# A change to a kernel

A Trainium2 kernel in raw Bass. Each change is traced through the code before it is run; then its result is given, and at the end why.

## The inputs

From the reference program:

~~~python
kernel_name = 'mk_cond_seq_d2_seqx_r2_1227d1'
~~~

The reference program's inputs, by name, type and shape:

~~~text
x: float32 [16, 512, 512]
condB_t: float32 [16]
itok_B_0_7: int32 [16]
L0_cond_W1: float32 [128, 512]
L0_cond_b1: float32 [512]
L0_cond_W2: float32 [512, 512]
L0_cond_b2: float32 [512]
L0_cond_Wsc: float32 [512, 512]
L0_cond_bsc: float32 [512]
L0_cond_Wsh: float32 [512, 512]
L0_cond_bsh: float32 [512]
L0_cond_gamma: float32 [512, 512]
L0_cond_beta: float32 [512, 512]
L0_cond_W_in: float32 [512, 512]
L0_cond_b_in: float32 [512]
L0_cond_W_out: float32 [512, 512]
L0_cond_b_out: float32 [512]
L1_cond_Wi: float32 [8, 512, 2048]
L1_cond_bi: float32 [8, 2048]
L1_cond_Wo: float32 [8, 2048, 512]
L1_cond_bo: float32 [8, 512]
L1_cond_gamma: float32 [8, 512]
L1_cond_beta: float32 [8, 512]
~~~

## The kernel

This version passes the check below. Parts that the changes do not touch are left out, as marked.

~~~python
from contextlib import ExitStack
import numpy as np
import concourse.bass as bass
from concourse import mybir
P = 128
F32 = mybir.dt.float32
F32R = mybir.dt.float32r
I32 = mybir.dt.int32
ACT = mybir.ActivationFunctionType
ALU = mybir.AluOpType
AXIS_X = mybir.AxisListType.X
B, S, D = 16, 512, 512
EMB = 128
EXPERTS, HID = 8, 2048
DC = D // P
ST = S // P
HT = HID // P
STEPS = B * HT
FIRST_PAIR = 2
LAG = 2
LAST = 5
EPS_A = 1e-5
EPS_B = 1e-12
# ... lines 24 to 27 left out
ROUND = float(3 << 22)
PI_BELOW = 3.1415925
X_STATS, X_TOTALS, X_CENTRE, X_AFFINE, X_SILU, X_SPLIT, W_IN = range(7)
A_TOTALS, A_CENTRE, A_AFFINE, A_SILU, A_SPLIT, W_OUT, BO = range(7, 14)
STAGE_AT = {X_STATS: (-3,), X_TOTALS: (-1,), X_CENTRE: (-1,), X_AFFINE: (0,), X_SILU: (0,),
# ... lines 33 to 39 left out
STATS_FIRST = 1
BO_FIRST = 1
R_EVAC, R_STATS, R_CENTRE, R_OUT = 2, 6, 11, 12
TURN_AT = {2: (0, 1), 3: (1, 6), 4: (6, 11), 5: (11, 16)}
TURN_AT_0 = {2: (0, 3), 5: (3, 5), 7: (5, 9), 8: (9, 13), 9: (13, 16)}
BLOCK = 32
QUADS = [(h, s) for h in range(P // BLOCK) for s in range(P // BLOCK)]
def turn_of(b, which):
    return 2 * b + which
def splits_before(turn):
    return (DC - 1) * min(turn, 2) + DC * max(turn - 2, 0)
def splits_of(b, which, c):
    return splits_before(turn_of(b, which)) + (c if b == 0 else c + 1)
def block_a_due(k, stage):
    for b in range(1, B):
        for m, at in enumerate((STAGE_AT_1 if b == 1 else STAGE_AT)[stage]):
            if k == HT * (b - 1) + at:
                yield b, m
def last_norm_due(k, at):
    b, rest = divmod(k - at, HT)
    if rest == 0 and 0 <= b - 1 < B - 1:
        yield b - 1
def const_columns():
    half = EMB // 2
    step = np.float32(-np.log(10000.0) / (half - 1))
    freq = np.exp((np.arange(half, dtype=np.float32) * step).astype(np.float64)).astype(np.float32)
    turns = np.repeat(np.float32([0.0, 0.25]), half)
    radians = np.repeat(np.float32([0.0, np.pi / 2]), half)
    return np.stack([np.concatenate([freq, freq]), turns, radians], axis=1).astype(np.float32)
def build(nc, xT, itok, head, W1, W2, cond_w, bias_rows, affine, W_in, W_out,
          expert_w, expert_bi, expert_rows, mv_dram, y):
    ctx = ExitStack()
    with ctx:
        def sb(name, shape, dt=F32):
            return ctx.enter_context(nc.sbuf_tensor(name, shape, dt))
        def ps(name):
            return ctx.enter_context(nc.psum_tensor(name, [P, 512], F32))
        def sem(name):
            return ctx.enter_context(nc.semaphore(name))
        affine_sb = sb("affine_sb", [P, DC, 2, S])
# ... lines 80 to 82 left out
        work = sb("work", [P, DC, S])
# ... lines 84 to 87 left out
        NSTAGE = 3
        stage = sb("stage", [P, NSTAGE, 2, 2, 512])
        NWI, NWO = 2, 3
# ... lines 91 to 95 left out
        NG = 3
        g_hi = sb("g_hi", [P, NG, S], F32R)
        g_lo = sb("g_lo", [P, NG, S], F32R)
        EXTRA = STEPS - LAST + NG
        def of_k(ring, slots, extra, part):
            def at(k):
                if k < EXTRA:
                    return ring[:, k % slots, :]
                return extra[:, 2 * (k - EXTRA) + part, :]
            return at
# ... lines 106 to 119 left out
        cond_sb = sb("cond_sb", [P, DC, 2, BLOCK])
        bn = sb("bn", [P, DC, 6])
        mean_less = sb("mean_less", [P, DC])
        mv = sb("mv", [P, 2, 2])
        mv_all = sb("mv_all", [P, 2, P, 2])
        mean_bn = sb("mean_bn", [P, 2, 6])
        mean_all = sb("mean_all", [P, 4, 2])
        var_sum = sb("var_sum", [P, 2])
        var_part = sb("var_part", [P, 2])
        rstd_all = sb("rstd", [P, 4])
        minus_half = sb("minus_half", [P, ST])
        average = sb("average", [P, P])
        dev = sb("dev", [P, 2, 2])
        bn_r = sb("bn_r", [P, ST, 6])
        mv_r = sb("mv_r", [P, ST, 2])
        ve_r = sb("ve_r", [P, ST])
        rstd_r = sb("rstd_r", [P, ST])
        w1_raw = g_sb[:, 0, :]
        t_sb, cc, small_sb = head_sb[:, 0:B], head_sb[:, B:B + 3], head_sb[:, B + 3:]
        b_in = small_sb[:, BIN:BIN + DC]
        w2_raw = stage[:, 0].rearrange("p a b n -> p (a b) n")
        def cond_raw(m):
            return stage[:, 1 + m // 2, m % 2].rearrange("p h (c n) -> p (h c) n", n=2 * P)
        b2_row, bcond_row = (x_sb[1][0:1, a:b, :].rearrange("p c n -> p (c n)") for a, b in ((0, 1), (1, 3)))
        ones = rows[0:1, 0, :]
        w_raw = [r_sb, x2_turned]
        out_acc = [ps(f"out_acc{n}") for n in range(ST)]
        hid_ps = [ps(f"hid_ps{n}") for n in range(2)]
        blk_ps = [ps(f"blk_ps{n}") for n in range(2)]
# ... lines 149 to 154 left out
        ld_w_in = [sem(f"ld_w_in{c}") for c in range(DC)]
        ld_w_out = sem("ld_w_out")
# ... lines 157 to 165 left out
        s_m1turn = sem("s_m1turn")
        s_pad, s_ones = sem("s_pad"), sem("s_ones")
        s_zero, s_average = sem("s_zero"), sem("s_average")
        s_whi, s_wlo = sem("s_whi"), [sem("s_wlo0"), sem("s_wlo1")]
        s_wlopool = sem("s_wlopool")
        s_avg = sem("s_avg")
        s_dev, s_mean0, s_sq, s_var0 = sem("s_dev"), sem("s_mean0"), sem("s_sq"), sem("s_var0")
        s_half = sem("s_half")
        s_bn, s_bnbias = sem("s_bn"), sem("s_bnbias")
        s_mv = sem("s_mv")
        st_mv = sem("st_mv")
        ld_mv = sem("ld_mv")
        s_mean_bn, s_var_sum = sem("s_mean_bn"), sem("s_var_sum")
        s_mean = sem("s_mean")
        s_ve, s_ve2 = sem("s_ve"), sem("s_ve2")
        s_stat = sem("s_stat")
        s_cen, s_aff = sem("s_cen"), sem("s_aff")
        s_silu, s_hhi = sem("s_silu"), sem("s_hhi")
        s_hlo = sem("s_hlo")
        s_blk = sem("s_blk")
# ... lines 186 to 196 left out
        s_r, s_rbn, s_rmv, s_rcen, s_rout = (sem(f"s_r{n}") for n in ("", "bn", "mv", "cen", "out"))
        s_rve, s_rstd = sem("s_rve"), sem("s_rstd")
        ticks = range(STEPS + LAG)
        def mean_var(b, which):
            return mean_all[:, 2 * (b % 2) + which, :]
        def mean(b, which):
            return mean_var(b, which)[:, 0:1]
        def rstd(b, which):
            return rstd_all[:, 2 * (b % 2) + which:2 * (b % 2) + which + 1]
        def block_bank(b, which, m):
            if b:
                return blk_ps[m % 2]
            return cond_bank[m] if which else out_acc[m]
        cond_bank = hid_ps + blk_ps
        stat_bank = [out_acc[0], blk_ps[1]]
        m1_bank, m2_bank = out_acc[2], out_acc[3]
        def half(t, h):
            return t[:, h * (DC // 2):(h + 1) * (DC // 2), :].rearrange("p c n -> p (c n)")
        block = ctx.enter_context(nc.Block())
        @block.sync
        def _(sp):
            def load(dst, src, done):
                sp.dma_start(dst, src).then_inc(done, 16)
            def load_cond(c):
                load(cond_raw(c).rearrange("p c n -> p (c n)"), cond_w[c], ld_cond[c])
            def load_affine(c):
                load(affine_sb[:, c], affine[c].rearrange("a p n -> p a n"), ld_affine[c])
            def load_w_in(c):
                load(w_raw[0][:, c, :], W_in[c * P:(c + 1) * P, :], ld_w_in[c])
# ... lines 226 to 244 left out
            def load_x(b):
                if b >= 2:
                    sp.wait_ge(s_turn, len(QUADS) * (b - 1))
                else:
                    sp.wait_ge(s_blk, DC)
                load(x_sb[b % 2][:, :, :], xT[b].rearrange("(c p) n -> p c n", p=P), ld_x[b % 2])
            def load_pair(p, expert):
                slot = p % NSTAGE
                if p < NSTAGE:
                    if p:
                        sp.wait_ge(s_mmcond, 2 * p)
                    else:
                        sp.wait_ge(s_mm2, 1)
                else:
                    sp.wait_ge(s_wolo, 2 * (p - NSTAGE) + 2)
                src = expert_w[bass.ds(expert, 1), p % (HT // 2)].rearrange("e p n -> p (e n)")
                sp.dma_start(stage[:, slot].rearrange("p a b n -> p (a b n)"), src) \
                  .then_inc(ld_stage[slot], 16)
            def load_bi(b, expert):
                if b >= 2:
                    sp.wait_ge(s_ghi, HT * (b - 1))
                    sp.wait_ge(s_bo, DC * (b - 1))
                sp.dma_start(bi_sb[:, b % 2, :], expert_bi[bass.ds(expert, 1)]
                             .rearrange("e p n -> p (e n)")).then_inc(ld_bi[b % 2], 16)
            def load_rows(b, expert):
                if b >= 1:
                    sp.wait_ge(s_rout, ST * b)
                sp.dma_start(rows[:, :, :].rearrange("p a n -> p (a n)"),
                             expert_rows[bass.ds(expert, 1), :].to_broadcast([P, 2 * D])) \
                  .then_inc(ld_rows, 16)
            def store_y(b):
                sp.wait_ge(s_rout, ST * (b + 1))
                sp.dma_start(y[b].rearrange("(s p) n -> p s n", p=P), r_sb[:, :, :]) \
                  .then_inc(st_y, 16)
# ... lines 279 to 303 left out
        def _(pe):
            def strips(bank, src, w, width, start=False, stop=False):
                for j in range(P // BLOCK):
                    last = pe.matmul(bank[BLOCK * j:BLOCK * (j + 1), 0:width], src, w(j),
                                     start=start, stop=stop)
                return last
            zeros = x2_hi[0][:, 0, :]
            def keep_warm(bank, n):
                for _ in range(n):
                    pe.matmul(bank[:, :], zeros[:, 0:P], zeros, start=True, stop=True)
            def average_of(which, col, src):
                cols = src.shape[1]
                pe.matmul(stat_bank[which][:, col:col + cols], average[:, :], src,
                          start=True, stop=True).then_inc(s_avg, 1)
            def of_w(w):
                split = w.rearrange("p (c j q) -> p j c q", j=P // BLOCK, q=BLOCK)
                return lambda j: split[:, j]
            def of_cond(w):
                return lambda j: w[:, j * 2 * BLOCK:(j + 1) * 2 * BLOCK]
            def scale_shift_bias(c):
                bias = bcond_row[:, 2 * P * c:2 * P * (c + 1)]
                strips(cond_bank[c], ones[:, 0:BLOCK], of_cond(bias), 2 * BLOCK, start=True)
            def scale_shift(c):
                pe.wait_ge(ld_cond[c], 16)
                for k in range(DC):
                    last = strips(cond_bank[c], m2[:, k, :], of_cond(cond_raw(c)[:, k, :]), 2 * BLOCK,
                                  stop=(k == DC - 1))
                last.then_inc(s_mmcond, 1)
            def w2_half(h):
                pe.wait_ge(ld_w2[h], 16)
                for k in range(h * (DC // 2), (h + 1) * (DC // 2)):
                    last = strips(m2_bank, m1[:, k, :], of_w(w2_raw[:, k, :]), P, stop=(k == DC - 1))
                return last
# ... lines 337 to 340 left out
            pe.wait_ge(s_sin, 1)
            strips(m1_bank, enc_sin[:, :], of_w(w1_raw), P, start=True, stop=True).then_inc(s_mm1, 1)
            keep_warm(hid_ps[0], 9)
            pe.wait_ge(s_ones, 1)
            pe.wait_ge(ld_bias, 16)
            strips(m2_bank, ones[:, 0:BLOCK], of_w(b2_row), P, start=True)
            pe.wait_ge(s_average, 1)
            pe.wait_ge(s_mv, 1)
            average_of(0, 0, mv[:, 0, 0:1])
            pe.wait_ge(s_pad, 2)
            pe.wait_ge(s_m1, DC)
            w2_half(0)
            scale_shift_bias(0)
            scale_shift_bias(1)
            pe.wait_ge(s_sq, 1)
            average_of(0, 1, dev[:, 0, 1:2])
            w2_half(1).then_inc(s_mm2, 1)
            scale_shift_bias(2)
            scale_shift_bias(3)
            keep_warm(out_acc[1], 3)
            pe.wait_ge(s_m2, 1)
            scale_shift(0)
            keep_warm(out_acc[1], 6)
            def three(dst, w, xs, start=False, stop=False):
                for i, (wp, xp) in enumerate(((0, 0), (0, 1), (1, 0))):
                    last = pe.matmul(dst, w[wp], xs[xp], start=start and i == 0, stop=stop and i == 2)
                return last
            def block_products(b, which, m, c):
                cols = slice(m * P, (m + 1) * P)
                return three(block_bank(b, which, m)[:, :],
                             (w_hi[which][:, c, cols], w_lo[which][:, c, cols]),
                             (h_hi[:, c, :], h_lo[:, c, :]), start=(c == 0), stop=(c == DC - 1))
            def first_products(which, m, c):
                cols = slice(m * P, (m + 1) * P)
                bank = block_bank(0, which, m)[:, :]
                if c == 0:
                    if m == 0:
                        pe.wait_ge(ld_w_out if which else ld_w_in[0], 16)
                        pe.wait_ge(s_silu, DC * which + 1)
                    return pe.matmul(bank, w_raw[which][:, 0, cols], work[:, 0, :], start=True, stop=False)
                stop = c == DC - 1
                if m == 0:
                    pe.wait_ge(s_hhi, splits_of(0, which, c))
                    if which and c < DC - 1:
                        pe.wait_ge(s_wlopool, c)
                    else:
                        pe.wait_ge(s_wlo[which], 1 if which else c)
                pe.matmul(bank, w_hi[which][:, c, cols], h_hi[:, c, :], start=False, stop=False)
                pe.matmul(bank, w_lo[which][:, c, cols], h_hi[:, c, :], start=False, stop=False)
                if m == 0:
                    pe.wait_ge(s_hlo, splits_of(0, which, c))
                last = pe.matmul(bank, w_hi[which][:, c, cols], h_lo[:, c, :], start=False, stop=stop)
                if stop:
                    last.then_inc(s_blk, 1)
                return last
# ... lines 396 to 410 left out
            def up(k):
                b, i = divmod(k, HT)
                pe.wait_ge(s_wilo, k + 1)
                if k >= 2:
                    pe.wait_ge(s_ghi, k - 1)
                for c in range(DC):
                    if i == 0:
                        pe.wait_ge(s_x2lo, DC * b + c + 1)
                    last = three(hid_ps[k % 2][:, :], (wi_hi[:, k % NWI, c, :], wi_lo[:, k % NWI, c, :]),
                                 (x2_hi[b % 2][:, c, :], x2_lo[b % 2][:, c, :]),
                                 start=(c == 0), stop=(c == DC - 1))
                last.then_inc(s_up, 1)
            def down(k, tiles=range(ST)):
# ... lines 424 to 426 left out
                for s in tiles:
                    if i == 0 and b >= 1:
                        pe.wait_ge(s_r, ST * (b - 1) + s + 1)
                    cols = slice(s * P, (s + 1) * P)
                    last = three(out_acc[s][:, :], (g_hi_of(k)[:, cols], g_lo_of(k)[:, cols]),
                                 (wo_hi_of(k), wo_lo_of(k)),
                                 start=(i == 0), stop=(i == HT - 1))
                    if i == HT - 1 and s < ST - 1:
                        last.then_inc(s_acc, 1)
                return last
            for c in range(DC):
                for m in range(DC):
                    first_products(0, m, c)
                    if m == (0 if c else 1) and c + 1 < DC:
                        scale_shift(c + 1)
            keep_warm(blk_ps[0], 4)
            pe.wait_ge(s_mv, turn_of(0, 1) + 1)
            average_of(1, 0, mv[:, 1, 0:1])
            keep_warm(blk_ps[0], 3)
            pe.wait_ge(s_sq, 2)
            average_of(1, 1, dev[:, 1, 1:2])
            keep_warm(blk_ps[0], 10)
            for c in range(DC // 2):
                for m in range(DC):
                    first_products(1, m, c)
            for m in range(DC):
                for c in range(DC // 2, DC):
                    first_products(1, m, c)
            for k in ticks:
# ... lines 456 to 468 left out
        def _(act):
            def copy(out, in_):
                return act.activation(out, in_, ACT.Copy)
            def load_table(function):
                act.activation(table_use[:, :], cc[:, 0:1], function)
            act.wait_ge(s_enc, 8)
            act.activation(enc_sin[:, 0:B], enc[:, 3, :], ACT.Sin).then_inc(s_sin, 1)
            load_table(ACT.Silu)
            act.wait_ge(ld_head, 16)
            act.wait_ge(s_m1turn, 1)
            for m in range(DC):
                act.activation(m1[:, m, 0:B], m1_raw[:, m, 0:B], ACT.Silu,
                               bias=small_sb[:, B1 + m:B1 + m + 1]).then_inc(s_m1, 1)
            def w_hi_part(n, c):
                act.wait_ge(ld_w_out if n else ld_w_in[c], 16)
                copy(w_hi[n][:, c, :], w_raw[n][:, c, :]).then_inc(s_whi, 1)
            def wi_hi_part(k):
                slot = k // 2 % NSTAGE
                act.wait_ge(ld_stage[slot], 16 * (k // 2 // NSTAGE + 1))
                if k >= NWI:
                    act.wait_ge(s_up, k - NWI + 1)
                copy(wi_hi[:, k % NWI].rearrange("p c n -> p (c n)"), stage[:, slot, k % 2, 0, :]) \
                    .then_inc(s_wihi, 1)
            def wo_hi_part(k):
                slot = k // 2 % NSTAGE
                if NWO <= k < EXTRA:
                    act.wait_ge(s_down, k - NWO + 1)
                copy(wo_hi_of(k), stage[:, slot, k % 2, 1, :]).then_inc(s_wohi, 1)
            def gelu(k):
                b, i = divmod(k, HT)
                if i == 0:
                    act.wait_ge(ld_bi[b % 2], 16 * (b // 2 + 1))
                act.wait_ge(s_up, k + 1)
                if k >= 2:
                    act.wait_ge(s_glo, k - 1)
                act.activation(g_sb[:, k % 2, :], hid_ps[k % 2][:, :], ACT.Gelu,
                               bias=bi_sb[:, b % 2, i:i + 1]).then_inc(s_gelu, 1)
                if NG <= k < EXTRA:
                    act.wait_ge(s_down, k - NG + 1)
                act.activation(g_hi_of(k), hid_ps[k % 2][:, :], ACT.Gelu,
                               bias=bi_sb[:, b % 2, i:i + 1]).then_inc(s_ghi, 1)
            def silu(b, which, c):
                at = work[:, c, :]
                if turn_of(b, which) == 0:
                    act.wait_ge(s_cond, c + 1)
                act.wait_ge(s_aff, DC * turn_of(b, which) + c + 1)
                act.activation(at, at, ACT.Silu, scale=cond_sb[:, c, 0, b:b + 1],
                               bias=cond_sb[:, c, 1, b:b + 1]).then_inc(s_silu, 1)
            def h_hi_part(b, which, c):
                if turn_of(b, which):
                    act.wait_ge(s_blk, DC * turn_of(b, which))
                act.wait_ge(s_silu, DC * turn_of(b, which) + c + 1)
                copy(h_hi[:, c, :], work[:, c, :]).then_inc(s_hhi, 1)
            def a_evac(b, m):
                act.wait_ge(s_blk, DC * turn_of(b, 0) + m + 1)
                act.activation(work[:, m, :], block_bank(b, 0, m)[:, :], ACT.Identity,
                               bias=small_sb[:, BIN + m:BIN + m + 1]).then_inc(s_a, 1)
            def x2_hi_part(b, m):
                if m == 0 and b >= 2:
                    act.wait_ge(s_up, HT * (b - 1))
                act.wait_ge(s_x2, DC * b + m + 1)
                copy(x2_hi[b % 2][:, m, :], x_sb[b % 2][:, m, :]).then_inc(s_x2hi, 1)
            def bo_part(b, m):
                act.wait_ge(s_x2lo, DC * b + m + 1)
                if m == 0:
                    act.wait_ge(ld_bi[b % 2], 16 * (b // 2 + 1))
                xm = x_sb[b % 2][:, m, :]
                act.activation(xm, xm, ACT.Identity, bias=bi_sb[:, b % 2, HT + m:HT + m + 1]) \
                   .then_inc(s_bo, 1)
            silu(0, 0, 0)
            for c in range(1, DC):
                w_hi_part(0, c)
                silu(0, 0, c)
                h_hi_part(0, 0, c)
            for c in range(1, DC):
                w_hi_part(1, c)
            w_hi_part(0, 0)
            w_hi_part(1, 0)
            for k in range(FIRST_PAIR):
                wi_hi_part(k)
                wo_hi_part(k)
            silu(0, 1, 0)
            for c in range(1, DC):
                silu(0, 1, c)
# ... lines 553 to 583 left out
        def _(dve):
            def lo_part(out, full, hi):
                return dve.tensor_tensor(out, full, hi.bitcast(F32), ALU.subtract)
            def stats(b, which, m):
                turn = turn_of(b, which)
                if (b, which) == (0, 0):
                    dve.wait_ge(ld_first[m], 16)
                elif b == 0:
                    dve.wait_ge(s_blk, m + 1)
                elif which:
                    dve.wait_ge(s_a, DC * (b - 1) + m + 1)
                else:
                    dve.wait_ge(ld_x[b % 2], 16 * ((b + 1) // 2))
                if turn >= 1:
                    dve.wait_ge(s_mv, turn)
                if (b, which) == (0, 1):
                    src = block_bank(0, 0, m)[:, :]
                else:
                    src = (work if which else x_sb[b % 2])[:, m, :]
                dve.bn_stats(bn[:, m, :], src).then_inc(s_bn, 1)
                if m == DC - 1:
                    dve.wait_ge(s_bn, DC * (turn + 1))
                    if (b, which) == (0, 1):
                        means = bn[:, :, 1:6:3]
                        dve.tensor_tensor(means, means, b_in.unsqueeze(2).to_broadcast([P, DC, 2]), ALU.add) \
                           .then_inc(s_bnbias, 1)
                        dve.wait_ge(s_bnbias, 1)
                    dve.bn_aggr(mv[:, which, :], bn[:, :, :]).then_inc(s_mv, 1)
            def totals(b, which):
                turn = turn_of(b, which) - 2
                both = mv_all[:, which, :, :]
                dve.wait_ge(ld_mv, 16 * (turn + 1))
                dve.bn_stats(mean_bn[:, which, :], both[:, :, 0]).then_inc(s_mean_bn, 1)
                dve.tensor_reduce(var_sum[:, which:which + 1], both[:, :, 1], AXIS_X, ALU.add) \
                   .then_inc(s_var_sum, 1)
                dve.wait_ge(s_mean_bn, turn + 1)
                dve.bn_aggr(mean_var(b, which), mean_bn[:, which, :]).then_inc(s_mean, 1)
            def first_mean(which):
                bank = stat_bank[which]
                dve.wait_ge(s_avg, 2 * which + 1)
                dve.tensor_tensor(dev[:, which, 0:1], mv[:, which, 0:1], bank[:, 0:1], ALU.subtract) \
                   .then_inc(s_dev, 1)
                if which:
                    dve.tensor_tensor(mean_less[:, :], bank[:, 0:1].to_broadcast([P, DC]), b_in, ALU.subtract) \
                       .then_inc(s_mean0, 1)
                else:
                    dve.tensor_copy(mean(0, which), bank[:, 0:1]).then_inc(s_mean0, 1)
                dve.wait_ge(s_dev, which + 1)
                dve.scalar_tensor_tensor(out=dev[:, which, 1:2], in0=dev[:, which, 0:1],
                                         scalar=dev[:, which, 0:1], in1=mv[:, which, 1:2],
                                         op0=ALU.mult, op1=ALU.add).then_inc(s_sq, 1)
            def first_var(which):
                dve.wait_ge(s_avg, 2 * which + 2)
                dve.tensor_scalar(mean_var(0, which)[:, 1:2], stat_bank[which][:, 1:2], EPS_A, None,
                                  ALU.add).then_inc(s_var0, 1)
            def centre(b, which, c):
                if b == 0:
                    dve.wait_ge(s_mean0, which + 1)
                else:
                    dve.wait_ge(s_mean, turn_of(b, which) - 1)
                if (b, which) == (0, 0):
                    dve.wait_ge(ld_affine[c], 16)
                else:
                    dve.wait_ge(s_hlo, splits_before(turn_of(b, which)))
                if (b, which) == (0, 1):
                    src = block_bank(0, 0, c)[:, :]
                else:
                    src = (work if which else x_sb[b % 2])[:, c, :]
                dve.scalar_tensor_tensor(out=work[:, c, :], in0=src,
                                         scalar=mean_less[:, c:c + 1] if (b, which) == (0, 1) else mean(b, which),
                                         in1=affine_sb[:, c, 0, :], op0=ALU.subtract, op1=ALU.mult) \
                   .then_inc(s_cen, 1)
            def affine(b, which, c):
                at = work[:, c, :]
                if (b, which, c) == (0, 0, 0):
                    dve.wait_ge(ld_beta0, 16)
                dve.wait_ge(s_stat, turn_of(b, which) + 1)
                dve.wait_ge(s_cen, DC * turn_of(b, which) + c + 1)
                dve.scalar_tensor_tensor(out=at, in0=at, scalar=rstd(b, which),
                                         in1=affine_sb[:, c, 1, :], op0=ALU.mult, op1=ALU.add) \
                   .then_inc(s_aff, 1)
            def h_lo_part(b, which, c):
                dve.wait_ge(s_hhi, splits_of(b, which, c))
                lo_part(h_lo[:, c, :], work[:, c, :], h_hi[:, c, :]).then_inc(s_hlo, 1)
            def x2_evac(b, m):
                dve.wait_ge(s_blk, DC * turn_of(b, 1) + m + 1)
                xm = x_sb[b % 2][:, m, :]
                bank = block_bank(b, 1, m)
                dve.scalar_tensor_tensor(out=xm, in0=bank[:, :],
                                         scalar=small_sb[:, BOUT + m:BOUT + m + 1], in1=xm,
                                         op0=ALU.add, op1=ALU.add).then_inc(s_x2, 1)
            def x2_lo_part(b, m):
                dve.wait_ge(s_x2hi, DC * b + m + 1)
                lo_part(x2_lo[b % 2][:, m, :], x_sb[b % 2][:, m, :], x2_hi[b % 2][:, m, :]) \
                    .then_inc(s_x2lo, 1)
            def turn(b, q):
                h, s = QUADS[q]
                if q == 0:
                    dve.wait_ge(s_bo, DC * (b + 1))
                    if b >= 1:
                        dve.wait_ge(s_r, ST * b)
                    else:
                        dve.wait_ge(s_wlo[1], 2)
                quad = lambda t, n: t[BLOCK * n:BLOCK * (n + 1)]
                src = quad(x_sb[b % 2], h).rearrange("p c (t q j) -> p c t q j", q=P // BLOCK, j=BLOCK)
                dst = quad(x2_turned, s).rearrange("p t (c q j) -> p c t q j", q=P // BLOCK, j=BLOCK)
                dve.transpose(dst[:, :, :, h, :], src[:, :, :, s, :]).then_inc(s_turn, 1)
            def gelu_lo_part(k):
                dve.wait_ge(s_ghi, k + 1)
                lo_part(g_lo_of(k), g_sb[:, k % 2, :], g_hi_of(k)).then_inc(s_glo, 1)
            def wi_lo_part(k):
                dve.wait_ge(s_wihi, k + 1)
                lo_part(wi_lo[:, k % NWI].rearrange("p c n -> p (c n)"),
                        stage[:, k // 2 % NSTAGE, k % 2, 0, :],
                        wi_hi[:, k % NWI].rearrange("p c n -> p (c n)")).then_inc(s_wilo, 1)
            def wo_lo_part(k):
                dve.wait_ge(s_wohi, k + 1)
                lo_part(wo_lo_of(k), stage[:, k // 2 % NSTAGE, k % 2, 1, :], wo_hi_of(k)) \
                    .then_inc(s_wolo, 1)
            def r_evac(b, s):
                if b >= 1:
                    dve.wait_ge(st_y, 16 * b)
                dve.wait_ge(s_turn, len(QUADS) * (b + 1))
                if s < ST - 1:
                    dve.wait_ge(s_acc, (ST - 1) * b + s + 1)
                else:
                    dve.wait_ge(s_down, HT * (b + 1))
                dve.tensor_tensor(r_sb[:, s, :], out_acc[s][:, :], x2_turned[:, s, :], ALU.add) \
                   .then_inc(s_r, 1)
            def r_stats(b, s):
                dve.wait_ge(s_r, ST * b + s + 1)
                dve.bn_stats(bn_r[:, s, :], r_sb[:, s, :]).then_inc(s_rbn, 1)
            def r_mean_var(b, s):
                dve.wait_ge(s_rbn, ST * b + s + 1)
                dve.bn_aggr(mv_r[:, s, :], bn_r[:, s, :]).then_inc(s_rmv, 1)
            def r_guard(b, s):
                dve.wait_ge(s_rmv, ST * b + s + 1)
                dve.tensor_scalar(ve_r[:, s:s + 1], mv_r[:, s, 1:2], EPS_B, None, ALU.add).then_inc(s_rve, 1)
            def r_centre(b, s):
                dve.wait_ge(ld_rows, 16 * (b + 1))
                dve.wait_ge(s_rmv, ST * b + s + 1)
                dve.scalar_tensor_tensor(out=r_sb[:, s, :], in0=r_sb[:, s, :],
                                         scalar=mv_r[:, s, 0:1], in1=rows[:, 0, :],
                                         op0=ALU.subtract, op1=ALU.mult).then_inc(s_rcen, 1)
            def r_out(b, s):
                dve.wait_ge(s_rstd, ST * b + s + 1 if b == B - 1 else ST * (b + 1))
                dve.wait_ge(s_rcen, ST * b + s + 1)
                dve.scalar_tensor_tensor(out=r_sb[:, s, :], in0=r_sb[:, s, :],
                                         scalar=rstd_r[:, s:s + 1], in1=rows[:, 1, :],
                                         op0=ALU.mult, op1=ALU.add).then_inc(s_rout, 1)
            dve.memset(minus_half[:, :], -0.5).then_inc(s_half, 1)
            dve.memset(average[:, :], 1.0 / P).then_inc(s_average, 1)
            dve.wait_ge(ld_head, 16)
            ang, tmp, turns, red = (enc[:, n, :] for n in range(4))
            dve.tensor_scalar(ang, t_sb[:, :], 5000.0, cc[:, 0:1], ALU.mult, ALU.mult).then_inc(s_enc, 1)
            dve.wait_ge(s_enc, 1)
            dve.tensor_scalar(tmp, ang, float(1 / (2 * np.pi)), cc[:, 1:2], ALU.mult, ALU.add) \
               .then_inc(s_enc, 1)
            dve.wait_ge(s_enc, 2)
            dve.tensor_scalar(turns, tmp, ROUND, ROUND, ALU.add, ALU.subtract).then_inc(s_enc, 1)
            for n, (part, src) in enumerate(((TURN_1, ang), (TURN_2, red), (TURN_3, red))):
                dve.wait_ge(s_enc, 3 + n)
                dve.scalar_tensor_tensor(out=red, in0=turns, scalar=-part, in1=src,
                                         op0=ALU.mult, op1=ALU.add).then_inc(s_enc, 1)
            dve.wait_ge(s_enc, 6)
            dve.tensor_scalar(tmp, red, cc[:, 2:3], PI_BELOW, ALU.add, ALU.min).then_inc(s_enc, 1)
            dve.wait_ge(s_enc, 7)
            dve.tensor_scalar(red, tmp, -PI_BELOW, None, ALU.max).then_inc(s_enc, 1)
            def w_lo_part(n, c, his):
                dve.wait_ge(s_whi, his)
                lo_part(w_lo[n][:, c, :], w_raw[n][:, c, :], w_hi[n][:, c, :]).then_inc(s_wlo[n], 1)
            def cond_turn(c):
                dve.wait_ge(s_mmcond, c + 1)
                dve.transpose(cond_sb[:, c].rearrange("p k r -> p (k r)"), cond_bank[c][:, 0:2 * BLOCK]) \
                   .then_inc(s_cond, 1)
            dve.wait_ge(s_mm1, 1)
            dve.transpose(m1_raw[:, :, :].rearrange("p c r -> p (c r)"), m1_bank[:, 0:P]).then_inc(s_m1turn, 1)
            for m in range(DC):
                stats(0, 0, m)
            first_mean(0)
            first_var(0)
            dve.wait_ge(s_mm2, 1)
            dve.transpose(m2[:, :, :].rearrange("p c r -> p (c r)"), m2_bank[:, 0:P]).then_inc(s_m2, 1)
            centre(0, 0, 0)
            cond_turn(0)
            affine(0, 0, 0)
            centre(0, 0, 1)
# ... lines 771 to 780 left out
            affine(0, 0, 3)
            cond_turn(3)
            w_lo_part(0, 3, 3)
            h_lo_part(0, 0, 3)
            for m in range(DC):
                stats(0, 1, m)
            first_mean(1)
            first_var(1)
            centre(0, 1, 0)
            affine(0, 1, 0)
            centre(0, 1, 1)
            affine(0, 1, 1)
            centre(0, 1, 2)
            affine(0, 1, 2)
# ... lines 795 to 860 left out
        def _(pool):
            def spread(b, which):
                turn = turn_of(b, which) - 2
                pool.wait_ge(s_mv, turn_of(b, which) + 1)
                pool.dma_start(mv_dram[turn].rearrange("(p a) -> p a", a=2), mv[:, which, :]) \
                    .then_inc(st_mv, 16)
                pool.wait_ge(st_mv, 16 * (turn + 1))
                pool.dma_start(mv_all[:, which, :, :].rearrange("p a n -> p (a n)"),
                               mv_dram[turn:turn + 1, :].to_broadcast([P, 2 * P])) \
                    .then_inc(ld_mv, 16)
            def power(b, which, ve):
                pool.tensor_tensor(rstd(b, which), ve, minus_half[:, 0:1], ALU.pow).then_inc(s_stat, 1)
            def first_rstd(which):
                pool.wait_ge(s_var0, which + 1)
                power(0, which, mean_var(0, which)[:, 1:2])
            def norm_rstd(b, which):
                turn = turn_of(b, which) - 2
                pool.wait_ge(s_var_sum, turn + 1)
                pool.tensor_scalar(var_part[:, 0:1], var_sum[:, which:which + 1], 1.0 / P, EPS_A,
                                   ALU.mult, ALU.add).then_inc(s_ve, 1)
                pool.wait_ge(s_mean, turn + 1)
                pool.wait_ge(s_ve, turn + 1)
                pool.tensor_tensor(var_part[:, 1:2], var_part[:, 0:1], mean_var(b, which)[:, 1:2],
                                   ALU.add).then_inc(s_ve2, 1)
                pool.wait_ge(s_ve2, turn + 1)
                power(b, which, var_part[:, 1:2])
            def norm_stats(b, which):
                spread(b, which)
                norm_rstd(b, which)
            def row_rstd(b, s, n):
                pool.wait_ge(s_rve, ST * b + s + n)
                pool.tensor_tensor(rstd_r[:, s:s + n], ve_r[:, s:s + n], minus_half[:, 0:n], ALU.pow) \
                    .then_inc(s_rstd, n)
            def row_stats(b):
                pool.wait_ge(s_rmv, ST * (b + 1))
                pool.tensor_scalar(ve_r[:, :], mv_r[:, :, 1], 1.0, EPS_B, ALU.mult, ALU.add) \
                    .then_inc(s_rve, ST)
                row_rstd(b, 0, ST)
            pool.memset(x2_hi[0][:, 0, :].bitcast(F32), 0.0).then_inc(s_zero, 1)
            pool.memset(enc_sin[:, B:], 0.0).then_inc(s_pad, 1)
            pool.memset(m1[:, :, B:], 0.0).then_inc(s_pad, 1)
            pool.memset(ones, 1.0).then_inc(s_ones, 1)
            pool.wait_ge(s_half, 1)
            first_rstd(0)
            for c in range(1, DC - 1):
                pool.wait_ge(s_whi, DC - 1 + c)
                pool.tensor_tensor(w_lo[1][:, c, :], w_raw[1][:, c, :], w_hi[1][:, c, :].bitcast(F32),
                                   ALU.subtract).then_inc(s_wlopool, 1)
            first_rstd(1)
            norm_stats(1, 0)
# ... lines 911 to 920 left out
def pack_experts(Wi, Wo):
    wi = Wi.reshape(EXPERTS, DC, P, HT, P).transpose(0, 3, 2, 1, 4).reshape(EXPERTS, HT, P, D)
    wo = Wo.reshape(EXPERTS, HT, P, D)
    both = np.concatenate([wi, wo], axis=3).reshape(EXPERTS, HT // 2, 2, P, 2 * D)
    return np.ascontiguousarray(both.transpose(0, 1, 3, 2, 4).reshape(EXPERTS, HT // 2, P, 4 * D))
def kernel(**inputs):
# ... lines 927 to 929 left out
    A = {name[8:]: value for name, value in a.items() if name.startswith("L0_cond_")}
    E = {name[8:]: value for name, value in a.items() if name.startswith("L1_cond_")}
    def columns(v):
        return v.reshape(-1, P).T
    def chunks(w):
        return w.reshape(DC, P, D).transpose(1, 0, 2).reshape(P, DC * D)
# ... lines 936 to 955 left out
    args = {name[3:]: nc.dram_tensor(name, value.shape, mybir.dt.from_np(value.dtype),
                                     kind="ExternalInput").ap() for name, value in arrays.items()}
    args["y"] = nc.dram_tensor("out_y", (B, S, D), F32, kind="ExternalOutput").ap()
    args["mv_dram"] = nc.dram_tensor("mv_dram", (2 * B, 2 * P), F32, kind="Internal").ap()
# ... lines 960 to 963 left out
~~~

## The check

Each version is built for the chip and then run in the instruction-level simulator with its race detector on. The run must end, and the outputs must be finite and agree with the reference within bounds. A version can fail by a data race, a semaphore race, a deadlock, NaN or inf, wrong values, a read of memory that it has not written, or a refusal by the build. The simulator fills memory that was never written with NaN and refuses most reads of bytes that still belong to an earlier tile.

## Change 1, to the kernel above

~~~diff
--- before.py
+++ after.py
@@ -43,6 +43,7 @@
 TURN_AT = {2: (0, 1), 3: (1, 6), 4: (6, 11), 5: (11, 16)}
 TURN_AT_0 = {2: (0, 3), 5: (3, 5), 7: (5, 9), 8: (9, 13), 9: (13, 16)}
 BLOCK = 32
+HALVES = [slice(0, S // 2), slice(S // 2, S)]
 QUADS = [(h, s) for h in range(P // BLOCK) for s in range(P // BLOCK)]
 def turn_of(b, which):
     return 2 * b + which
@@ -129,7 +130,11 @@
         rstd_all = sb("rstd", [P, 4])
         minus_half = sb("minus_half", [P, ST])
         average = sb("average", [P, P])
-        dev = sb("dev", [P, 2, 2])
+        minus_average = sb("minus_average", [P, P])
+        eps_columns = sb("eps_columns", [P, 2])
+        minus_ref = sb("minus_ref", [P, 1])
+        bias_less = sb("bias_less", [P, DC])
+        dev = sb("dev", [P, 2])
         bn_r = sb("bn_r", [P, ST, 6])
         mv_r = sb("mv_r", [P, ST, 2])
         ve_r = sb("ve_r", [P, ST])
@@ -171,6 +176,8 @@
         s_avg = sem("s_avg")
         s_dev, s_mean0, s_sq, s_var0 = sem("s_dev"), sem("s_mean0"), sem("s_sq"), sem("s_var0")
         s_half = sem("s_half")
+        s_ref, s_minusref, s_biasless = sem("s_ref"), sem("s_minusref"), sem("s_biasless")
+        s_affhalf, s_siluhalf = sem("s_affhalf"), sem("s_siluhalf")
         s_bn, s_bnbias = sem("s_bn"), sem("s_bnbias")
         s_mv = sem("s_mv")
         st_mv = sem("st_mv")
@@ -208,7 +215,7 @@
                 return blk_ps[m % 2]
             return cond_bank[m] if which else out_acc[m]
         cond_bank = hid_ps + blk_ps
-        stat_bank = [out_acc[0], blk_ps[1]]
+        stat_bank, ref_bank = [out_acc[0], blk_ps[1]], hid_ps[0]
         m1_bank, m2_bank = out_acc[2], out_acc[3]
         def half(t, h):
             return t[:, h * (DC // 2):(h + 1) * (DC // 2), :].rearrange("p c n -> p (c n)")
@@ -311,10 +318,21 @@
             def keep_warm(bank, n):
                 for _ in range(n):
                     pe.matmul(bank[:, :], zeros[:, 0:P], zeros, start=True, stop=True)
-            def average_of(which, col, src):
+            def average_of(col, src, by=average, start=True, stop=True, bank=stat_bank[0]):
                 cols = src.shape[1]
-                pe.matmul(stat_bank[which][:, col:col + cols], average[:, :], src,
-                          start=True, stop=True).then_inc(s_avg, 1)
+                return pe.matmul(bank[:, col:col + cols], by[:, :], src, start=start, stop=stop)
+            def minus_reference():
+                pe.wait_ge(s_average, 2)
+                pe.wait_ge(s_ones, 3)
+                pe.wait_ge(s_bn, DC + 1)
+                average_of(0, bn[:, 0, 1:2], minus_average, stop=False, bank=ref_bank)
+                average_of(0, b_in[:, 0:1], minus_average, start=False, bank=ref_bank).then_inc(s_ref, 1)
+            def second_averages():
+                average_of(0, eps_columns[:, :], stop=False, bank=stat_bank[1])
+                keep_warm(blk_ps[0], 4)
+                pe.wait_ge(s_sq, 2)
+                average_of(0, mv[:, 1, :], start=False, bank=stat_bank[1])
+                average_of(2, mv[:, 1, 0:1], minus_average, bank=stat_bank[1]).then_inc(s_avg, 1)
             def of_w(w):
                 split = w.rearrange("p (c j q) -> p j c q", j=P // BLOCK, q=BLOCK)
                 return lambda j: split[:, j]
@@ -346,14 +364,14 @@
             strips(m2_bank, ones[:, 0:BLOCK], of_w(b2_row), P, start=True)
             pe.wait_ge(s_average, 1)
             pe.wait_ge(s_mv, 1)
-            average_of(0, 0, mv[:, 0, 0:1])
+            average_of(0, mv[:, 0, 0:1]).then_inc(s_avg, 1)
             pe.wait_ge(s_pad, 2)
             pe.wait_ge(s_m1, DC)
             w2_half(0)
             scale_shift_bias(0)
             scale_shift_bias(1)
             pe.wait_ge(s_sq, 1)
-            average_of(0, 1, dev[:, 0, 1:2])
+            average_of(1, dev[:, 1:2]).then_inc(s_avg, 1)
             w2_half(1).then_inc(s_mm2, 1)
             scale_shift_bias(2)
             scale_shift_bias(3)
@@ -370,14 +388,18 @@
                 return three(block_bank(b, which, m)[:, :],
                              (w_hi[which][:, c, cols], w_lo[which][:, c, cols]),
                              (h_hi[:, c, :], h_lo[:, c, :]), start=(c == 0), stop=(c == DC - 1))
+            def first_chunk(which, m, n):
+                if m == 0:
+                    if n == 0:
+                        pe.wait_ge(ld_w_out if which else ld_w_in[0], 16)
+                        pe.wait_ge(s_siluhalf, which + 1)
+                    else:
+                        pe.wait_ge(s_silu, DC * which + 1)
+                pe.matmul(block_bank(0, which, m)[:, HALVES[n]], w_raw[which][:, 0, m * P:(m + 1) * P],
+                          work[:, 0, HALVES[n]], start=(n == 0), stop=False)
             def first_products(which, m, c):
                 cols = slice(m * P, (m + 1) * P)
                 bank = block_bank(0, which, m)[:, :]
-                if c == 0:
-                    if m == 0:
-                        pe.wait_ge(ld_w_out if which else ld_w_in[0], 16)
-                        pe.wait_ge(s_silu, DC * which + 1)
-                    return pe.matmul(bank, w_raw[which][:, 0, cols], work[:, 0, :], start=True, stop=False)
                 stop = c == DC - 1
                 if m == 0:
                     pe.wait_ge(s_hhi, splits_of(0, which, c))
@@ -434,19 +456,24 @@
                     if i == HT - 1 and s < ST - 1:
                         last.then_inc(s_acc, 1)
                 return last
-            for c in range(DC):
+            for n in range(len(HALVES)):
                 for m in range(DC):
+                    first_chunk(0, m, n)
+                    if (n, m) == (1, 1):
+                        scale_shift(1)
+            for c in range(1, DC):
+                for m in range(DC):
+                    if (c, m) == (DC - 1, DC - 1):
+                        minus_reference()
                     first_products(0, m, c)
-                    if m == (0 if c else 1) and c + 1 < DC:
+                    if m == 0 and c + 1 < DC:
                         scale_shift(c + 1)
-            keep_warm(blk_ps[0], 4)
-            pe.wait_ge(s_mv, turn_of(0, 1) + 1)
-            average_of(1, 0, mv[:, 1, 0:1])
-            keep_warm(blk_ps[0], 3)
-            pe.wait_ge(s_sq, 2)
-            average_of(1, 1, dev[:, 1, 1:2])
-            keep_warm(blk_ps[0], 10)
-            for c in range(DC // 2):
+            second_averages()
+            keep_warm(blk_ps[0], 8)
+            for n in range(len(HALVES)):
+                for m in range(DC):
+                    first_chunk(1, m, n)
+            for c in range(1, DC // 2):
                 for m in range(DC):
                     first_products(1, m, c)
             for m in range(DC):
@@ -508,12 +535,16 @@
                 act.activation(g_hi_of(k), hid_ps[k % 2][:, :], ACT.Gelu,
                                bias=bi_sb[:, b % 2, i:i + 1]).then_inc(s_ghi, 1)
             def silu(b, which, c):
-                at = work[:, c, :]
                 if turn_of(b, which) == 0:
                     act.wait_ge(s_cond, c + 1)
+                args = dict(scale=cond_sb[:, c, 0, b:b + 1], bias=cond_sb[:, c, 1, b:b + 1])
+                at = work[:, c, :]
+                if (b, c) == (0, 0):
+                    act.wait_ge(s_affhalf, which + 1)
+                    act.activation(at[:, HALVES[0]], at[:, HALVES[0]], ACT.Silu, **args).then_inc(s_siluhalf, 1)
+                    at = at[:, HALVES[1]]
                 act.wait_ge(s_aff, DC * turn_of(b, which) + c + 1)
-                act.activation(at, at, ACT.Silu, scale=cond_sb[:, c, 0, b:b + 1],
-                               bias=cond_sb[:, c, 1, b:b + 1]).then_inc(s_silu, 1)
+                act.activation(at, at, ACT.Silu, **args).then_inc(s_silu, 1)
             def h_hi_part(b, which, c):
                 if turn_of(b, which):
                     act.wait_ge(s_blk, DC * turn_of(b, which))
@@ -542,7 +573,11 @@
                 h_hi_part(0, 0, c)
             for c in range(1, DC):
                 w_hi_part(1, c)
+            act.wait_ge(s_ref, 1)
+            copy(minus_ref[:, :], ref_bank[:, 0:1]).then_inc(s_minusref, 1)
             w_hi_part(0, 0)
+            act.wait_ge(s_minusref, 1)
+            act.activation(bias_less[:, :], b_in, ACT.Identity, bias=minus_ref[:, 0:1]).then_inc(s_biasless, 1)
             w_hi_part(1, 0)
             for k in range(FIRST_PAIR):
                 wi_hi_part(k)
@@ -605,8 +640,9 @@
                     dve.wait_ge(s_bn, DC * (turn + 1))
                     if (b, which) == (0, 1):
                         means = bn[:, :, 1:6:3]
-                        dve.tensor_tensor(means, means, b_in.unsqueeze(2).to_broadcast([P, DC, 2]), ALU.add) \
-                           .then_inc(s_bnbias, 1)
+                        dve.wait_ge(s_biasless, 1)
+                        dve.tensor_tensor(means, means, bias_less[:, :].unsqueeze(2).to_broadcast([P, DC, 2]),
+                                          ALU.add).then_inc(s_bnbias, 1)
                         dve.wait_ge(s_bnbias, 1)
                     dve.bn_aggr(mv[:, which, :], bn[:, :, :]).then_inc(s_mv, 1)
             def totals(b, which):
@@ -618,24 +654,29 @@
                    .then_inc(s_var_sum, 1)
                 dve.wait_ge(s_mean_bn, turn + 1)
                 dve.bn_aggr(mean_var(b, which), mean_bn[:, which, :]).then_inc(s_mean, 1)
-            def first_mean(which):
-                bank = stat_bank[which]
-                dve.wait_ge(s_avg, 2 * which + 1)
-                dve.tensor_tensor(dev[:, which, 0:1], mv[:, which, 0:1], bank[:, 0:1], ALU.subtract) \
-                   .then_inc(s_dev, 1)
-                if which:
-                    dve.tensor_tensor(mean_less[:, :], bank[:, 0:1].to_broadcast([P, DC]), b_in, ALU.subtract) \
-                       .then_inc(s_mean0, 1)
-                else:
-                    dve.tensor_copy(mean(0, which), bank[:, 0:1]).then_inc(s_mean0, 1)
-                dve.wait_ge(s_dev, which + 1)
-                dve.scalar_tensor_tensor(out=dev[:, which, 1:2], in0=dev[:, which, 0:1],
-                                         scalar=dev[:, which, 0:1], in1=mv[:, which, 1:2],
+            def first_mean():
+                bank = stat_bank[0]
+                dve.wait_ge(s_avg, 1)
+                dve.tensor_tensor(dev[:, 0:1], mv[:, 0, 0:1], bank[:, 0:1], ALU.subtract).then_inc(s_dev, 1)
+                dve.tensor_copy(mean(0, 0), bank[:, 0:1]).then_inc(s_mean0, 1)
+                dve.wait_ge(s_dev, 1)
+                dve.scalar_tensor_tensor(out=dev[:, 1:2], in0=dev[:, 0:1], scalar=dev[:, 0:1], in1=mv[:, 0, 1:2],
                                          op0=ALU.mult, op1=ALU.add).then_inc(s_sq, 1)
-            def first_var(which):
-                dve.wait_ge(s_avg, 2 * which + 2)
-                dve.tensor_scalar(mean_var(0, which)[:, 1:2], stat_bank[which][:, 1:2], EPS_A, None,
+            def first_var():
+                dve.wait_ge(s_avg, 2)
+                dve.tensor_scalar(mean_var(0, 0)[:, 1:2], stat_bank[0][:, 1:2], EPS_A, None,
                                   ALU.add).then_inc(s_var0, 1)
+            def second_squares():
+                dve.wait_ge(s_mv, turn_of(0, 1) + 1)
+                dve.scalar_tensor_tensor(out=mv[:, 1, 1:2], in0=mv[:, 1, 0:1], scalar=mv[:, 1, 0:1],
+                                         in1=mv[:, 1, 1:2], op0=ALU.mult, op1=ALU.add).then_inc(s_sq, 1)
+            def second_mean_var():
+                bank = stat_bank[1]
+                dve.wait_ge(s_avg, 3)
+                dve.tensor_scalar(mean_var(0, 1)[:, 1:2], bank[:, 0:1], bank[:, 2:3], bank[:, 1:2],
+                                  ALU.mult, ALU.add).then_inc(s_var0, 1)
+                dve.tensor_tensor(mean_less[:, :], bank[:, 0:1].to_broadcast([P, DC]), bias_less[:, :],
+                                  ALU.subtract).then_inc(s_mean0, 1)
             def centre(b, which, c):
                 if b == 0:
                     dve.wait_ge(s_mean0, which + 1)
@@ -654,14 +695,18 @@
                                          in1=affine_sb[:, c, 0, :], op0=ALU.subtract, op1=ALU.mult) \
                    .then_inc(s_cen, 1)
             def affine(b, which, c):
-                at = work[:, c, :]
+                at, beta = work[:, c, :], affine_sb[:, c, 1, :]
                 if (b, which, c) == (0, 0, 0):
                     dve.wait_ge(ld_beta0, 16)
                 dve.wait_ge(s_stat, turn_of(b, which) + 1)
                 dve.wait_ge(s_cen, DC * turn_of(b, which) + c + 1)
-                dve.scalar_tensor_tensor(out=at, in0=at, scalar=rstd(b, which),
-                                         in1=affine_sb[:, c, 1, :], op0=ALU.mult, op1=ALU.add) \
-                   .then_inc(s_aff, 1)
+                if (b, c) == (0, 0):
+                    dve.scalar_tensor_tensor(out=at[:, HALVES[0]], in0=at[:, HALVES[0]], scalar=rstd(b, which),
+                                             in1=beta[:, HALVES[0]], op0=ALU.mult, op1=ALU.add) \
+                       .then_inc(s_affhalf, 1)
+                    at, beta = at[:, HALVES[1]], beta[:, HALVES[1]]
+                dve.scalar_tensor_tensor(out=at, in0=at, scalar=rstd(b, which), in1=beta,
+                                         op0=ALU.mult, op1=ALU.add).then_inc(s_aff, 1)
             def h_lo_part(b, which, c):
                 dve.wait_ge(s_hhi, splits_of(b, which, c))
                 lo_part(h_lo[:, c, :], work[:, c, :], h_hi[:, c, :]).then_inc(s_hlo, 1)
@@ -733,6 +778,7 @@
                                          op0=ALU.mult, op1=ALU.add).then_inc(s_rout, 1)
             dve.memset(minus_half[:, :], -0.5).then_inc(s_half, 1)
             dve.memset(average[:, :], 1.0 / P).then_inc(s_average, 1)
+            dve.memset(minus_average[:, :], -1.0 / P).then_inc(s_average, 1)
             dve.wait_ge(ld_head, 16)
             ang, tmp, turns, red = (enc[:, n, :] for n in range(4))
             dve.tensor_scalar(ang, t_sb[:, :], 5000.0, cc[:, 0:1], ALU.mult, ALU.mult).then_inc(s_enc, 1)
@@ -760,8 +806,8 @@
             dve.transpose(m1_raw[:, :, :].rearrange("p c r -> p (c r)"), m1_bank[:, 0:P]).then_inc(s_m1turn, 1)
             for m in range(DC):
                 stats(0, 0, m)
-            first_mean(0)
-            first_var(0)
+            first_mean()
+            first_var()
             dve.wait_ge(s_mm2, 1)
             dve.transpose(m2[:, :, :].rearrange("p c r -> p (c r)"), m2_bank[:, 0:P]).then_inc(s_m2, 1)
             centre(0, 0, 0)
@@ -784,8 +830,8 @@
             h_lo_part(0, 0, 3)
             for m in range(DC):
                 stats(0, 1, m)
-            first_mean(1)
-            first_var(1)
+            second_squares()
+            second_mean_var()
             centre(0, 1, 0)
             affine(0, 1, 0)
             centre(0, 1, 1)
@@ -900,6 +946,8 @@
             pool.memset(enc_sin[:, B:], 0.0).then_inc(s_pad, 1)
             pool.memset(m1[:, :, B:], 0.0).then_inc(s_pad, 1)
             pool.memset(ones, 1.0).then_inc(s_ones, 1)
+            pool.memset(eps_columns[:, 0:1], 0.0).then_inc(s_ones, 1)
+            pool.memset(eps_columns[:, 1:2], EPS_A).then_inc(s_ones, 1)
             pool.wait_ge(s_half, 1)
             first_rstd(0)
             for c in range(1, DC - 1):
~~~

### Trace

1. Hunks in order.
- `HALVES`: column slices 0:256 and 256:512.
- SBUF: `minus_average`, `eps_columns`, `minus_ref`, `bias_less` are new; `dev` shrinks to [P, 2].
- Semaphores: `s_ref`, `s_minusref`, `s_biasless`, `s_affhalf`, `s_siluhalf`. `ref_bank` is `hid_ps[0]`.
- PE: `average_of` is rewritten; `minus_reference`, `second_averages` and `first_chunk` (half columns) are new; the turn 0 and 1 loops are rewritten.
- ACT: the first chunk's silu is halved; `minus_ref` and `bias_less` are produced.
- DVE: `bias_less` goes into `bn`; `second_squares` and `second_mean_var` replace the second use of `first_mean` and `first_var`; affine is halved; one memset is added.
- Pool: two memsets of `eps_columns`.

2. Space. The tensors' own bytes grow by 512+8+4+16-8 = 532 per partition. The total cannot be formed from the printed lines. Five more semaphores are taken; their total is also partly hidden.

3. Do the half-column matmuls start correctly? `start=(n == 0)`: for each m, columns 0:256 start, which clears the bits of the whole bank on four quadrants. Then n=1 writes 256:512 without start, finds clear bits and overwrites, as the Trainium skill's PSUM page states. Chunks 1 to 3 then accumulate over 0:512, where all bits are set. Between n=0 and n=1 nothing else starts in `out_acc[m]`. `scale_shift(1)` writes `hid_ps[1]`. Correct data.

4. Are those banks free in turn 0? `out_acc[0]` was read by `first_var`, `out_acc[2]` by the m1 transpose, `out_acc[3]` by the m2 transpose. PE waits `s_siluhalf >= 1`, which follows `s_affhalf >= 1`, raised by `affine(0,0,0)`, behind all three reads on the in-order DVE queue. That wait covers them.

5. Half counters. `affine(0,0,0)` raises `s_affhalf` to 1, then `s_aff` to 1. `silu(0,0,0)` raises `s_siluhalf` to 1 and `s_silu` to 1. Chunks 1 to 3 bring `s_aff` and `s_silu` to 4. Turn 1 chunk 0 gives halves 2, then 5. The PE waits are `which + 1` and `DC * which + 1`, so 1, 1, 2, 5. They match. While one engine handles half 1, the next touches only half 0 of `work[:, 0]`; the bytes are disjoint. Half 0 of silu is covered by its own count for the PE.

6. Can `scale_shift(1)` block? It now follows (n, m) = (1, 1), so it needs `s_silu >= 1`, hence `affine(0,0,0)` and `cond_turn(0)`. The DVE issues both before `cond_turn(1)`, and `scale_shift(0)` was issued earlier. No cycle. `scale_shift(2)` and `(3)` come at m == 0 of c=1 and c=2, as before.

7. `minus_reference` sits before `first_products(0, 3, 3)`. It waits `s_average >= 2` (two DVE memsets), `s_ones >= 3` (three Pool memsets, all before `first_rstd(0)`) and `s_bn >= 5`. The fifth `s_bn` is `stats(0,1,0)`, which waits `s_blk >= 1`, raised by (m=0, c=3), three products earlier. Before it DVE needs `cond_turn(3)` (`s_mmcond` 4, issued at c=2) and `s_hhi` 3, which ACT reaches without `s_ref`. The DVE lines 771 to 780 are left out. `stats(0,1,3)` needs `s_blk >= 4`, after `minus_reference`, but that is not what PE waits for. No deadlock.

8. Then ACT: `wait_ge(s_ref, 1)` comes after silu, h_hi for turn 0 and `w_hi_part(1, 1..3)`. `bias_less` needs `s_minusref` 1 and `ld_w_in[0]`. DVE waits `s_biasless >= 1` only after four bn_stats, which need `s_blk` 4; PE gives it without any ACT step from behind `s_ref`. The chain PE, ACT, DVE ends.

9. Is `bn[:, 0, 1:2]` safe while the DVE later adds in place to `means`? The addition follows `s_biasless`, after `s_minusref`, after `s_ref`, which is on the second matmul; matmuls complete in order, so the first one's read is done.

10. Does `ref_bank` collide? `hid_ps[0]` was last read by `cond_turn(0)`, before `stats(0,1,0)` on DVE, whose count is waited on. ACT reads column 0 after `s_ref`; meanwhile PE writes `out_acc[3]`, `blk_ps[1]` and `blk_ps[0]`. PE returns to `hid_ps[0]` in `first_chunk(1,0,0)` behind `s_siluhalf >= 2`, raised by ACT after the copy. Ordered.

11. `second_averages` writes `blk_ps[1]` before `s_sq`. Its earlier reader `cond_turn(3)` precedes the `s_bn` of 5. `keep_warm(blk_ps[0], 4)` follows `cond_turn(2)` likewise. The removed `s_mv` wait is implied by `s_sq >= 2`, since `second_squares` waits `s_mv >= 2`. `eps_columns` is covered by `s_ones >= 3`. `b_in` reaches PE through `s_sin`, `s_enc`, `ld_head`.

12. Accumulation there: eps start=True on columns 0:2, then `mv[:, 1, :]` start=False adds. Column 2 then starts, clearing bits but not the data of 0:2, and nothing adds to 0:2 afterwards. Values remain readable. `s_avg` totals 1, 2, 3, and the waits are 1, 2, 3.

13. Arithmetic. `ref_bank` holds -avg(mean0 + b0) = -r on every partition. `bias_less` = b - r, so `mv` mean is m' = mean - r. `second_squares` stores m'^2 + var. Column 0 is M', column 1 is E2 + eps, column 2 is -M'. `tensor_scalar` gives M'·(-M') + E2 + eps: variance plus eps. `mean_less` = M' - b + r, so centre gives x + b - (M' + r). Right.

14. Operands. `tensor_scalar` has one PSUM tensor and two PSUM pointer scalars of one dtype; the skill's PSUM page says pointer scalars do not count against the single PSUM input. `tensor_tensor` pairs PSUM with SBUF. The PSUM slices in `average_of` and `second_mean_var` are [P, 1] or [P, 2] fp32. The ACT input `b_in` has a [P, 1] bias. The default `bank=stat_bank[0]` is bound after `stat_bank` exists. `eps_columns` on Pool is SBUF.

15. Semaphore meetings. `s_ones` and `s_average` now have several increments, but each set comes from one engine in program order; a Pool instruction completes only when all eight cores have, so `>= 1` means the `ones` memset. `s_sq`, `s_var0` and `s_mean0` come from DVE alone, two each, waited at 1 and 2.

16. Turn 1 reuse. `first_chunk(1,3,0)` overwrites `blk_ps[1]` behind `s_siluhalf` 2, after `centre(0,1,0)`, which waits `s_mean0 >= 2`; both reads in `second_mean_var` are done. `centre(0,1,0)` overwrites `work[:, 0]`, read by turn 0's chunk matmuls; these precede `s_blk` 4, already waited on. `mean(0, 1)` is never read.

17. Weighing: no fault is found. The riskiest new access is PE's read of `bn[:, 0, 1:2]` amid DVE's in-place update, closed by `dve.wait_ge(s_biasless, 1)`. What stays uncertain is the hidden space total and hidden uses in the omitted lines. The forecast is a pass.

Verdict before the run: it passes the check (chance of passing: 88 in 100).

### Result

The version passed the check. It also gave the right result on a Trainium2 chip.

## Why change 1 passed

A near version failed with a data race:

~~~text
PsumBankConflict: PSUM bank conflict (core 0): Activation READ(blk_ps1) and the earlier PE WRITE(blk_ps1) both use PSUM bank 7, partitions 0-31, and nothing orders them: the earlier instruction is PE instruction #178 and engine Activation is only synchronized with PE instructions through #174.
Prior Instruction I-1473 :  PE Matmult out=[dt.float32@blk_ps1_set:[[512, 128], [1, 2]]] in=[dt.float32@eps_columns_set:[[2, 128], [1, 2]], dt.float32@average_set:[[128, 128], [1, 128]]] start_tensor_calc=True stop_tensor_calc=False tile_size=(128, 128) tile_position=(0, 0) 
[cut]
~~~

From that version to this one:

~~~diff
--- before.py
+++ after.py
@@ -216,5 +216,5 @@
             return cond_bank[m] if which else out_acc[m]
         cond_bank = hid_ps + blk_ps
-        stat_bank = [out_acc[0], blk_ps[1]]
+        stat_bank, ref_bank = [out_acc[0], blk_ps[1]], hid_ps[0]
         m1_bank, m2_bank = out_acc[2], out_acc[3]
         def half(t, h):
@@ -326,6 +326,6 @@
                 pe.wait_ge(s_ones, 3)
                 pe.wait_ge(s_bn, DC + 1)
-                average_of(3, bn[:, 0, 1:2], minus_average, stop=False, bank=stat_bank[1])
-                average_of(3, b_in[:, 0:1], minus_average, start=False, bank=stat_bank[1]).then_inc(s_ref, 1)
+                average_of(0, bn[:, 0, 1:2], minus_average, stop=False, bank=ref_bank)
+                average_of(0, b_in[:, 0:1], minus_average, start=False, bank=ref_bank).then_inc(s_ref, 1)
             def second_averages():
                 average_of(0, eps_columns[:, :], stop=False, bank=stat_bank[1])
@@ -575,5 +575,5 @@
                 w_hi_part(1, c)
             act.wait_ge(s_ref, 1)
-            copy(minus_ref[:, :], stat_bank[1][:, 3:4]).then_inc(s_minusref, 1)
+            copy(minus_ref[:, :], ref_bank[:, 0:1]).then_inc(s_minusref, 1)
             w_hi_part(0, 0)
             act.wait_ge(s_minusref, 1)
~~~

The riskiest place is the new ACT read of the reference column, `copy(minus_ref[:, :], ref_bank[:, 0:1])`. ACT waits only on `s_ref`, which rides on the second matmul of `minus_reference`. PE does not stop there: it issues `first_products(0, 3, 3)`, then `second_averages`, whose first matmul writes `stat_bank[1]`, that is `blk_ps[1]`, from `eps_columns`. Nothing makes that matmul wait for ACT's copy.

`ref_bank = hid_ps[0]` keeps it right: the column lies in another bank, and PE's next write there is `first_chunk(1, 0, 0)`, behind `pe.wait_ge(s_siluhalf, which + 1)`, an increment ACT makes after the copy.

The near version put the column at `stat_bank[1][:, 3:4]`. Its message names the pair: Activation READ(blk_ps1) and the PE Matmult from `eps_columns` into blk_ps1, bank 7, with ACT synchronized with PE only through #174 while the write is #178. The columns differ (3 against 0:2), but the rule goes by bank and partitions. The message shows it, and the PSUM page states it: two engines on one bank and quadrant must be ordered, whatever the address. That page gives a hardware error for an actual overlap; the near version on a chip is not run.

The trace in hindsight. The forecast was right. Step 10 decided it: it asks whether `ref_bank` collides, lists PE's writes to other banks during the copy, and closes the return with `s_siluhalf >= 2`. Step 11 covers the earlier readers of `blk_ps[1]` and `blk_ps[0]`. Step 17 ranked the in-place update of `bn` as riskiest, while the near version failed at step 10's place.

Step 2 says "Five more semaphores are taken". The diff adds `s_ref`, `s_minusref`, `s_biasless`, `s_affhalf` and `s_siluhalf`, five, so that count holds; the sum of 532 for the tensors' own bytes holds too.

The result settles step 17's doubt about the hidden space total. Step 7 rested partly on left-out DVE lines, and said so.

To carry over. When a change adds a small PSUM result that another engine reads, look up the producer's next writes to any column of that bank and find the wait that puts them after the read.
